# A change to a kernel

A Trainium2 kernel in raw Bass. Each change is traced through the code before it is run; then its result is given, and at the end why.

## The inputs

The reference program's inputs, by name, type and shape:

~~~text
x: float32 [3125, 256]
src: int32 [103125]
dst: int32 [103125]
edge_attr_8: float32 [103125, 8]
edge_weight: float32 [103125]
L0_gnn_Wq: float32 [256, 256]
L0_gnn_Wk: float32 [256, 256]
L0_gnn_Wv: float32 [256, 256]
L0_gnn_Wo: float32 [256, 256]
L0_ffn_router_w1: float32 [256, 128]
L0_ffn_router_b1: float32 [128]
L0_ffn_router_w2: float32 [128, 6]
L0_ffn_router_b2: float32 [6]
L0_ffn_expert_w1: float32 [6, 256, 256]
L0_ffn_expert_b1: float32 [6, 256]
L0_ffn_expert_w2: float32 [6, 256, 256]
L0_ffn_expert_b2: float32 [6, 256]
L0_ffn_expert_w3: float32 [6, 256, 256]
L0_ffn_expert_b3: float32 [6, 256]
L1_gnn_weight: float32 [256, 256]
L1_gnn_attn_l: float32 [4, 64]
L1_gnn_attn_r: float32 [4, 64]
L1_ffn_Wr: float32 [256, 8]
L1_ffn_br: float32 [8]
L1_ffn_W1: float32 [8, 256, 256]
L1_ffn_b1: float32 [8, 256]
L1_ffn_g1: float32 [8, 256]
L1_ffn_be1: float32 [8, 256]
L1_ffn_m1: float32 [8, 256]
L1_ffn_v1: float32 [8, 256]
L1_ffn_W2: float32 [8, 256, 256]
L1_ffn_b2: float32 [8, 256]
L1_ffn_g2: float32 [8, 256]
L1_ffn_be2: float32 [8, 256]
L1_ffn_m2: float32 [8, 256]
L1_ffn_v2: float32 [8, 256]
L1_ffn_Wo: float32 [8, 256, 256]
L1_ffn_bo: float32 [8, 256]
L2_gnn_W: float32 [2, 128, 256]
L2_gnn_b: float32 [2, 128]
L2_gnn_a: float32 [2, 256]
L2_ffn_weight: float32 [256, 256]
L2_ffn_bias: float32 [256]
L3_gnn_W: float32 [256, 256]
L3_gnn_b: float32 [256]
L3_ffn_gamma: float32 [256]
L3_ffn_beta: float32 [256]
L3_ffn_Wr: float32 [256, 8]
L3_ffn_br: float32 [8]
L3_ffn_W1: float32 [8, 256, 512]
L3_ffn_b1: float32 [8, 512]
L3_ffn_W2: float32 [8, 512, 256]
L3_ffn_b2: float32 [8, 256]
~~~

## The kernel

This version passes the check below. Parts that the changes do not touch are left out, as marked.

~~~python
import concourse.bass as bass
from concourse import mybir
from contextlib import ExitStack
fp32 = mybir.dt.float32
i32 = mybir.dt.int32
bf16 = mybir.dt.bfloat16
ALU = mybir.AluOpType
ACT = mybir.ActivationFunctionType
AX = mybir.AxisListType
P = 128
N = 3125
F = 256
E = 103125
TILES = -(-N // P)
NP = TILES * P
GROUP = 5
GROUPS = TILES // GROUP
EPS = 1e-5
class Scope:
    def __init__(self, nc, ctx, name):
        self.nc, self.ctx, self.name, self.sems = nc, ctx, name, []
        ctx.callback(self.clear)
    def sb(self, name, shape, dt=fp32):
        return self.ctx.enter_context(self.nc.sbuf_tensor(f"{self.name}_{name}", shape, dt))
    def ps(self, name, shape, dt=fp32):
        return self.ctx.enter_context(self.nc.psum_tensor(f"{self.name}_{name}", shape, dt))
    def sem(self, name):
        self.sems.append(self.nc.alloc_semaphore(f"{self.name}_{name}"))
        return self.sems[-1]
    def clear(self):
        self.nc.clear_and_free_semaphores(self.sems)
        self.nc.all_engine_barrier()
def rows(dram, g, n):
    return dram[bass.ds(g * n, n), :].rearrange("(t p) d -> p t d", p=P)
def across(vector, n):
    return vector.rearrange("(a n) -> a n", a=1).to_broadcast([P, n])
def rows_at(ap):
    return bass.IndirectOffsetOnAxis(ap=ap, axis=0)
def projection_phase(nc, name, ident_dram, a_dram, w_drams, out_drams, res_dram=None, bias_dram=None,
# ... lines 40 to 44 left out
    with ExitStack() as ctx:
        s = Scope(nc, ctx, name)
        ident = s.sb("ident", [P, P])
        w = s.sb("w", [P, 2, row])
        bias = s.sb("bias", [P, row]) if bias_dram is not None else None
# ... lines 50 to 52 left out
        stats = s.sb("stats", [P, GROUP, 6])
        mv = s.sb("mv", [P, GROUP, 2])
        std = s.sb("std", [P, GROUP])
        rstd = s.sb("rstd", [P, GROUP])
        epsb = s.sb("epsb", [P, 1])
        xn = [s.sb(f"xn{v}", [P, GROUP, F]) for v in range(2)]
        xT = [s.sb(f"xT{v}", [P, GROUP, 2, P]) for v in range(2)]
        prod = s.sb("prod", [P, F]) if dots else None
        og = [s.sb(f"og{v}", [P, GROUP, row]) for v in range(2)]
        tp = s.ps("tp", [P, 3 * 512])
        po = [s.ps(f"po{i}", [P, 1024]) for i in range(2)]
        const_loaded = s.sem("const_loaded")
        folded = s.sem("folded")
        eps_set = s.sem("eps_set")
        a_loaded = [s.sem(f"a_loaded{g}") for g in range(GROUPS)]
        res_loaded = s.sem("res_loaded")
        var_ready = s.sem("var_ready")
        std_ready = s.sem("std_ready")
        xn_ready = s.sem("xn_ready")
        turned = s.sem("turned")
        xT_ready = s.sem("xT_ready")
        product_ready = s.sem("product_ready")
        tile_out = s.sem("tile_out")
        stored = [s.sem(f"stored{v}") for v in range(2)]
# ... lines 77 to 79 left out
        def tiles_of(g):
            return slice(g * GROUP, (g + 1) * GROUP)
        with nc.Block() as block:
            @block.sync
            def _(sp):
                def load(g):
                    if not normalize:
                        sp.dma_start(a[:, tiles_of(g), :], rows(a_dram, g, GROUP * P)).then_inc(a_loaded[g], 16)
                load(0)
                sp.dma_start(ident[:], ident_dram).then_inc(const_loaded, 16)
                at = 0
                for m in w_drams:
                    sp.dma_start(w[:, :, at:at + m.shape[1]], m.rearrange("(k p) n -> p k n", p=P))\
                        .then_inc(const_loaded, 16)
                    at += m.shape[1]
                for v, (vec, _) in zip(dotv, dots):
                    sp.dma_start(v[:], across(vec, F)).then_inc(const_loaded, 16)
                if bias is not None:
                    sp.dma_start(bias[:, 0:nout], across(bias_dram, nout)).then_inc(const_loaded, 16)
                for g in range(1, GROUPS):
                    load(g)
                if own_res:
                    sp.dma_start(res[:], res_dram.rearrange("(t p) d -> p t d", p=P)).then_inc(res_loaded, 16)
                for g in range(GROUPS):
                    sp.wait_ge(tile_out, GROUP * g + GROUP)
                    at = 0
                    for o in out_drams:
                        sp.dma_start(rows(o, g, GROUP * P), og[g % 2][:, :, at:at + o.shape[1]]).then_inc(stored[g % 2], 16)
                        at += o.shape[1]
                for v in range(2):
                    sp.wait_ge(stored[v], 16 * len(out_drams) * len(range(v, GROUPS, 2)))
            @block.gpsimd
            def _(pool):
                pool.memset(epsb[:], EPS).then_inc(eps_set, 1)
                if gather_rows:
                    gather_rows(pool)
                if add_more:
                    add_more(pool)
            @block.scalar
            def _(act):
                act.wait_ge(eps_set, 1)
                for g in range(GROUPS):
                    if not normalize:
                        act.wait_ge(var_ready, g + 1)
                        act.activation(std[:], mv[:, :, 1], ACT.Sqrt, bias=epsb[:, 0:1]).then_inc(std_ready, 1)
                    act.wait_ge(turned, g + 1)
                    if g >= 2:
                        act.wait_ge(product_ready, GROUP * (g - 1))
                    act.activation(xT[g % 2][:].rearrange("p t k n -> p (t k n)"), tp[:, 0:2 * GROUP * P],
                                   ACT.Copy).then_inc(xT_ready, 1)
            @block.tensor
            def _(pe):
                def turn(g):
                    pe.wait_ge(xn_ready, g + 1)
                    if g >= 1:
                        pe.wait_ge(xT_ready, g)
                    for t in range(GROUP):
                        for k in range(2):
                            c = (t * 2 + k) * P
                            last = nc.tensor.transpose(tp[:, c:c + P], xn[g % 2][:, t, k * P:(k + 1) * P], ident[:])
                    last.then_inc(turned, 1)
                def product(g, t):
                    at = g * GROUP + t
                    if at >= 2:
                        pe.wait_ge(tile_out, at - 1)
                    for n0, n1 in cuts:
                        for k in range(2):
                            last = nc.tensor.matmul(po[at % 2][:, n0:n1], xT[g % 2][:, t, k, :], w[:, k, n0:n1],
                                                    start=(k == 0), stop=(k == 1))
                    last.then_inc(product_ready, 1)
                pe.wait_ge(const_loaded, 16 * n_const)
                turn(0)
                if dots:
                    pe.wait_ge(folded, 1)
                for g in range(GROUPS):
                    pe.wait_ge(xT_ready, g + 1)
                    product(g, 0)
                    product(g, 1)
                    if g + 1 < GROUPS:
                        turn(g + 1)
                    for t in range(2, GROUP):
                        product(g, t)
            @block.vector
            def _(dve):
                def fold():
                    at = nout
                    for v, (_, heads) in zip(dotv, dots):
                        for of in [w[:, k, :] for k in range(2)] + ([bias] if bias is not None else []):
# ... lines 168 to 174 left out
                def measure(g):
                    dve.wait_ge(a_loaded[g], 16)
                    for t in range(GROUP):
                        dve.bn_stats(stats[:, t, :], a[:, g * GROUP + t, :])
                    dve.drain()
                    for t in range(GROUP):
                        last = dve.bn_aggr(mv[:, t, :], stats[:, t, :])
                    last.then_inc(var_ready, 1)
                def scale(g):
                    if g >= 2:
                        dve.wait_ge(turned, g - 1)
                    if normalize:
                        normalize_group(dve, g, xn[g % 2], xn_ready)
                        return
                    dve.wait_ge(std_ready, g + 1)
                    dve.reciprocal(rstd[:], std[:])
                    dve.drain()
                    for t in range(GROUP):
                        last = dve.tensor_scalar(xn[g % 2][:, t, :], a[:, g * GROUP + t, :], mv[:, t, 0:1], rstd[:, t:t + 1],
                                                 ALU.subtract, ALU.mult)
                    last.then_inc(xn_ready, 1)
                def take(g, t):
                    at = g * GROUP + t
                    dve.wait_ge(product_ready, at + 1)
                    if t == 0 and g >= 2:
                        dve.wait_ge(stored[g % 2], 16 * len(out_drams) * (g // 2))
                    src, to = po[at % 2][:, 0:row], og[g % 2][:, t, :]
                    if bias is None and res is not None and res_dram is not None:
                        dve.tensor_tensor(to, src, res[:, at, :], ALU.add).then_inc(tile_out, 1)
                    elif bias is None:
                        dve.tensor_copy(to, src).then_inc(tile_out, 1)
                    elif res_dram is not None:
                        dve.tensor_tensor(to, src, bias[:], ALU.add)
                        dve.drain()
                        dve.tensor_tensor(to, to, res[:, at, :], ALU.add).then_inc(tile_out, 1)
                    else:
                        dve.tensor_tensor(to, src, bias[:], ALU.add).then_inc(tile_out, 1)
                if not normalize:
                    measure(0)
                    scale(0)
                else:
                    scale(0)
                dve.wait_ge(const_loaded, 16 * n_const)
                if dots:
                    fold()
                if own_res:
                    dve.wait_ge(res_loaded, 16)
                for g in range(GROUPS):
                    if g + 1 < GROUPS and not normalize:
                        measure(g + 1)
                    take(g, 0)
                    if g + 1 < GROUPS:
                        scale(g + 1)
                    for t in range(1, GROUP):
# ... lines 229 to 234 stand in the diff
    deep = w2 is not None
    KC = 2 if deep else MB
    halves = [(0, 3), (3, GROUP)]
    routed = len(router) == 4
    with ExitStack() as ctx:
        s = Scope(nc, ctx, name)
        ident = s.sb("ident", [P, P])
        wa = s.sb("wa", [P, Ex, 2, H])
        wb = s.sb("wb", [P, Ex, 2, F]) if deep else None
        wc = s.sb("wc", [P, Ex, KC, F])
        bc = s.sb("bc", [Ex, F])
        if routed:
            rw1 = s.sb("rw1", [P, 2, P])
            rb1 = s.sb("rb1", [P, 1])
            rw2 = s.sb("rw2", [P, Ex])
            rh = s.sb("rh", [P, GROUP * P])
        else:
            rw = s.sb("rw", [P, 2, Ex])
        rb = s.sb("rb", [P, Ex])
        sizes = [MB] + [2] * deep
        hb = [s.sb(f"hb{i}", [P, Ex, m]) for i, m in enumerate(sizes)]
        hs = [s.sb(f"hs{i}", [P, Ex, m]) if len(act) == 6 else None for i, (m, act) in enumerate(zip(sizes, hidden_act))]
        bn = [[s.sb(f"bn{i}{j}", [P, Ex, m]) for j in range(4)] if len(act) == 6 else None
              for i, (m, act) in enumerate(zip(sizes, hidden_act))]
# ... lines 259 to 261 left out
        epsb = s.sb("epsb", [P, 2])
        x = s.sb("x", [P, GROUP, F])
        stats = s.sb("stats", [P, GROUP, 6])
        mv = s.sb("mv", [P, GROUP, 2])
        std = s.sb("std", [P, GROUP])
        rstd = s.sb("rstd", [P, GROUP])
        xn = s.sb("xn", [P, GROUP, F])
        xT = s.sb("xT", [P, 2, GROUP * P])
# ... lines 270 to 274 left out
        before = s.sb("before", [P, Ex, Ex])
# ... lines 276 to 288 left out
        pA = s.ps("pA", [P, 4, 512])
        pC = s.ps("pC", [P, 3 * 512])
        pR = s.ps("pR", [P, 512])
        const_loaded = s.sem("const_loaded")
# ... lines 293 to 297 left out
        x_loaded = s.sem("x_loaded")
        var_ready = s.sem("var_ready")
        std_ready = s.sem("std_ready")
        xn_ready = s.sem("xn_ready")
        turned = s.sem("turned")
        xT_ready = s.sem("xT_ready")
# ... lines 304 to 317 left out
        stored = s.sem("stored")
# ... lines 319 to 325 left out
        loads = [(ident[:], ident_dram)]
# ... lines 327 to 335 left out
        loads += [(rb[:], across(router[-1], Ex))]
        if inner_norm:
            loads += [(gamma[:], across(inner_norm[0], F)), (beta[:], across(inner_norm[1], F))]
# ... lines 339 to 344 left out
        with nc.Block() as block:
            @block.sync
            def _(sp):
                sp.dma_start(x[:], rows(x_dram, 0, GROUP * P)).then_inc(x_loaded, 16)
                for to, of in loads:
                    sp.dma_start(to, of, allow_slow_non_contiguous=True).then_inc(const_loaded, 16)
                for to, of in feature_loads:
                    sp.dma_start(to, of, allow_slow_non_contiguous=True).then_inc(features_loaded, 16)
                for g in range(1, GROUPS):
                    sp.wait_ge(xn_ready, norms * g)
                    sp.dma_start(x[:], rows(x_dram, g, GROUP * P)).then_inc(x_loaded, 16)
                    for to, of in weight_loads[g - 1::GROUPS - 1]:
                        sp.dma_start(to, of).then_inc(weights_loaded, 16)
                sp.wait_ge(xn_ready, norms * GROUPS)
                sp.dma_start(x[:], rows(x_dram, 0, GROUP * P)).then_inc(x_loaded, 16)
                with sp.Fori(0, GROUPS - 1) as g:
                    sp.wait_ge(base_added, BANKS * g + BANKS)
                    sp.dma_start(x[:], rows(x_dram, g + 1, GROUP * P)).then_inc(x_loaded, 16)
                    sp.wait_ge(combined, OUT * g + (OUT + 1))
                    sp.dma_start(rows(out_dram, g, GROUP * P), acc[:]).then_inc(stored, 16)
                sp.wait_ge(combined, OUT * GROUPS + 1)
                sp.dma_start(rows(out_dram, GROUPS - 1, GROUP * P), acc[:]).then_inc(stored, 16)
                sp.wait_ge(stored, 16 * GROUPS + 16)
            @block.gpsimd
            def _(pool):
                pool.memset(epsb[:, 0:1], EPS)
                pool.memset(epsb[:, 1:2], 1e-3)
                pool.iota(steps[:], [[-1, Ex], [1, Ex]], base=0, channel_multiplier=0)
                pool.drain().then_inc(pool_set, 1)
                for sem in (logits_ready, xT_ready, turned, hidden_ready, combined):
                    pool.sem_inc(sem, 1)
                pool.sem_inc(stored, 16)
            @block.scalar
            def _(act):
                act.wait_ge(pool_set, 1)
                act.wait_ge(const_loaded, 16 * len(loads))
                if n_bn:
                    act.wait_ge(features_loaded, 16 * len(feature_loads))
                for b in bn:
                    if b is not None:
                        act.activation(b[3][:], b[3][:], ACT.Sqrt, bias=epsb[:, 1:2]).then_inc(bn_std, 1)
                if n_bn:
                    act.wait_ge(bn_ready, 1)
                with act.Fori(0, GROUPS) as g:
                    for i in range(norms):
                        act.wait_ge(var_ready, norms * g + i + 1)
                        act.activation(std[:], mv[:, :, 1], ACT.Sqrt, bias=epsb[:, 0:1]).then_inc(std_ready, 1)
                    act.wait_ge(turned, g + 2)
# ... lines 393 to 398 left out
                    last.then_inc(xT_ready, 1)
                    if routed:
                        for i, (t0, t1) in enumerate(halves):
                            act.wait_ge(router_hidden, 2 * g + i + 1)
                            act.activation(rh[:, t0 * P:t1 * P], pA[:, i, 0:(t1 - t0) * P], ACT.Relu,
                                           bias=rb1[:, 0:1]).then_inc(router_act, 1)
# ... lines 405 to 408 left out
                with act.Fori(0, GROUPS) as g:
                    j = 0
                    for e in range(Ex):
                        for layer, m_n in enumerate(sizes):
                            to = (h1, h2)[layer]
                            for t0, t1 in halves:
                                for m in range(m_n):
                                    act.wait_ge(hidden_product, HID * g + j + 1)
                                    scale = hs[layer][:, e, m:m + 1] if hs[layer] is not None else 1.0
                                    act.activation(to[:, m, t0 * P:t1 * P], pA[:, j % 4, 0:(t1 - t0) * P],
                                                   hidden_act[layer][0], bias=hb[layer][:, e, m:m + 1],
                                                   scale=scale).then_inc(hidden_ready, 1)
                                    j += 1
            @block.tensor
            def _(pe):
                pe.wait_ge(const_loaded, 16 * len(loads))
                with pe.Fori(0, GROUPS) as g:
                    pe.wait_ge(xn_ready, norms * g + norms)
                    pe.wait_ge(xT_ready, g + 1)
# ... lines 428 to 431 left out
                    last.then_inc(turned, 1)
                    pe.wait_ge(xT_ready, g + 2)
# ... lines 434 to 495 left out
            def _(dve):
                dve.wait_ge(const_loaded, 16 * len(loads))
# ... lines 498 to 516 left out
                with dve.Fori(0, GROUPS) as g:
                    dve.wait_ge(x_loaded, 16 * g + 16)
                    dve.wait_ge(turned, g + 1)
# ... lines 520 to 600 left out
PAIR = 2 * P
REGION = NP + PAIR
SLABS = 3
ROW = F + 4
TARGET_ROW, CHOICE, AHEAD, SHARE = F, F + 1, F + 2, F + 3
def sparse_moe_phase(nc, name, ident_dram, before_dram, x_dram, out_dram, sorted_dram, router, gate, w1, act_1, b1,
                     w2, b2, w3, b3, inner_norm=None, slab=None):
    Ex, _, H = w1.shape
    MB = H // P
# ... lines 610 to 612 left out
    BLOCKS = TILES + Ex
# ... lines 614 to 616 left out
    with ExitStack() as ctx:
        s = Scope(nc, ctx, name)
        ident = s.sb("ident", [P, P])
        earlier = s.sb("earlier", [P, P])
# ... lines 621 to 623 left out
        if slab:
            hw_dram, weight_slabs, slab_bias = slab
            hw = s.sb("hw", [P, TILES, F])
# ... lines 627 to 646 left out
        epsb = s.sb("epsb", [P, 1])
        zero = s.sb("zero", [P, ROW])
        x = s.sb("x", [P, TILES, F])
        xn = s.sb("xn", [P, TILES, ROW])
        stats = s.sb("stats", [P, GROUP, 6])
        mv = s.sb("mv", [P, GROUP, 2])
        std = s.sb("std", [P, GROUP])
        rstd = s.sb("rstd", [P, GROUP])
# ... lines 655 to 664 left out
        both = s.sb("both", [P, GROUP, Ex])
# ... lines 666 to 689 left out
        xs = s.sb("xs", [P, 2, ROW])
        xT = s.sb("xT", [P, 2, PAIR])
# ... lines 692 to 709 left out
        x_loaded = [s.sem(f"x_loaded{g}") for g in range(GROUPS)]
        const_loaded = s.sem("const_loaded")
# ... lines 712 to 725 left out
        var_ready = s.sem("var_ready")
        std_ready = s.sem("std_ready")
        xn_ready = s.sem("xn_ready")
        turned = s.sem("turned")
        xT_ready = s.sem("xT_ready")
# ... lines 731 to 764 left out
        def tiles_of(g):
            return slice(g * GROUP, (g + 1) * GROUP)
        def blocks_of(eng, run, loaded=None):
            for e in range(Ex):
# ... lines 769 to 771 left out
                first = eng.value_load(first_block[0:1, e:e + 1], min_val=0, max_val=BLOCKS - 1)
# ... lines 773 to 777 left out
        with nc.Block() as block:
# ... lines 779 to 874 left out
            def _(act):
# ... lines 876 to 881 left out
                for step in range(GROUPS + 1):
# ... lines 883 to 888 left out
                    if step < GROUPS:
# ... lines 890 to 895 left out
                        if routed:
                            for i, (t0, t1) in enumerate(((0, 3), (3, GROUP))):
                                act.wait_ge(router_hidden, 2 * step + i + 1)
                                act.activation(rh[:, t0 * P:t1 * P], pA[i][:, 0:(t1 - t0) * P], ACT.Relu,
                                               bias=rb1[:, 0:1]).then_inc(router_act, 1)
# ... lines 901 to 904 left out
                def run(e, b):
                    for j in range(HID):
                        act.wait_ge(hidden_product, b * HID + (j + 1))
                        if j < MB:
                            to, bias = h1[:, j, :], ha[:, e, j:j + 1]
                        else:
                            to, bias = h2[:, j - MB, :], hb[:, e, j - MB:j - MB + 1]
# ... lines 912 to 914 left out
            def _(pe):
# ... lines 916 to 985 left out
                def turn():
                    for a in range(2):
                        for k in range(2):
                            c = k * PAIR + a * P
                            last = nc.tensor.transpose(pX[:, c:c + P], xs[:, a, k * P:(k + 1) * P], ident[:])
                    last.then_inc(xs_turned, 1)
# ... lines 992 to 1020 left out
            def _(dve):
# ... lines 1022 to 1025 left out
                def norm(g):
                    dve.wait_ge(x_loaded[g], 16)
                    for i in range(norms):
# ... lines 1029 to 1041 left out
                        if i == 1:
                            dve.drain()
                            every = [P, GROUP, F]
                            mine = xn[:, tiles_of(g), 0:F]
# ... lines 1046 to 1051 left out
                def choose(g):
                    mine = tiles_of(g)
# ... lines 1054 to 1103 left out
                def put(g):
                    mine = tiles_of(g)
# ... lines 1106 to 1197 left out
                def copy_turned(b):
                    dve.wait_ge(xs_turned, b + 2)
                    dve.tensor_copy(xT[:].rearrange("p k n -> p (k n)"), pX[:, 0:2 * PAIR]).then_inc(xs_ready, 1)
                    dve.tensor_copy(side[:], xs[:, :, F:ROW]).then_inc(xs_read, 1)
                    dve.drain()
# ... lines 1203 to 1208 left out
                def weigh(e):
                    number_of = side[:, :, TARGET_ROW - F]
# ... lines 1211 to 1260 left out
BUCKETS = P
# ... lines 1262 to 1265 left out
EDGE = 1 + HEADS
BIG = 1e30
SCALE = float(HD) ** 0.5
ALL_BODIES = TILES * MAIN + 2 * SETS + SETS
# ... lines 1270 to 1286 left out
        mine = slice(g * GROUP, (g + 1) * GROUP)
# ... lines 1288 to 1293 left out
        bias = edges[:].bitcast(fp32)[:, mine, :, 1:EDGE]
# ... lines 1295 to 1298 left out
def front_phase(nc, name, a, ends_dram, keys_dram, order_dram, perm, counts, natural, place, main_bodies, edges, kv_dram,
                q_dram):
    with ExitStack() as ctx:
        s = Scope(nc, ctx, name)
        before = s.sb("before", [P, P])
# ... lines 1304 to 1325 left out
        mine = s.sb("mine", [P, BUCKETS])
# ... lines 1327 to 1337 left out
        ident = s.sb("ident", [P, P])
        w = s.sb("w", [P, 2, 3 * F])
        rows_in = [s.sb(f"rows_in{v}", [P, GROUP, F]) for v in range(2)]
        stats = s.sb("stats", [P, GROUP, 6])
        mv = s.sb("mv", [P, GROUP, 2])
        std = s.sb("std", [P, GROUP])
        rstd = s.sb("rstd", [P, GROUP])
        epsb = s.sb("epsb", [P, 1])
        xn = [s.sb(f"xn{v}", [P, GROUP, F]) for v in range(2)]
        xT = [s.sb(f"xT{v}", [P, GROUP, 2, P]) for v in range(2)]
# ... lines 1348 to 1350 left out
        tp = s.ps("tp", [P, 3 * 512])
        po = [s.ps(f"po{v}", [P, 1024]) for v in range(2)]
# ... lines 1353 to 1367 left out
        const_loaded = s.sem("const_loaded")
        rows_loaded = [s.sem(f"rows_loaded{g}") for g in range(GROUPS)]
        var_ready = s.sem("var_ready")
        std_ready = s.sem("std_ready")
        xn_ready = s.sem("xn_ready")
        turned = s.sem("turned")
        xT_ready = s.sem("xT_ready")
        product_ready = s.sem("product_ready")
        tile_out = s.sem("tile_out")
        stored = [s.sem(f"stored{v}") for v in range(2)]
        gather_edges, mark_unused = find_edges(nc, s, perm, a["edges"], edges)
        def tiles_of(g):
            return slice(g * GROUP, (g + 1) * GROUP)
        with nc.Block() as block:
            @block.sync
            def _(sp):
                sp.dma_start(ends[:], across(ends_dram, EDGE_ROWS)).then_inc(ends_loaded, 16)
                def load(g):
                    sp.dma_start(rows_in[g % 2][:], rows(a["x"], g, GROUP * P)).then_inc(rows_loaded[g], 16)
                load(0)
                sp.dma_start(ident[:], a["ident"]).then_inc(const_loaded, 16)
                for at, m in enumerate((a["L0_gnn_Wk"], a["L0_gnn_Wv"], a["L0_gnn_Wq"])):
                    sp.dma_start(w[:, :, at * F:(at + 1) * F], m.rearrange("(k p) n -> p k n", p=P)).then_inc(const_loaded, 16)
                load(1)
                sp.dma_start(before[:], a["before"]).then_inc(before_loaded, 16)
                for g in range(2, GROUPS):
                    sp.wait_ge(xn_ready, g - 1)
                    load(g)
                sp.wait_ge(scattered, 16 * TILES)
                sp.dma_start(perm[:, 0:TILES, :], order_dram.rearrange("(k p) c -> p k c", p=P)).then_inc(perm_loaded, 16)
# ... lines 1398 to 1427 left out
                def deviate(g):
                    act.wait_ge(var_ready, g + 1)
                    act.activation(std[:], mv[:, :, 1], ACT.Sqrt, bias=epsb[:, 0:1]).then_inc(std_ready, 1)
                def copy_turned(g):
                    act.wait_ge(turned, g + 1)
                    if g >= 2:
                        act.wait_ge(product_ready, GROUP * (g - 1))
                    act.activation(xT[g % 2][:].rearrange("p t k n -> p (t k n)"), tp[:, 0:2 * GROUP * P],
                                   ACT.Copy).then_inc(xT_ready, 1)
# ... lines 1437 to 1466 left out
                def turn(g):
                    pe.wait_ge(xn_ready, g + 1)
                    if g >= 1:
                        pe.wait_ge(xT_ready, g)
                    for t in range(GROUP):
                        for k in range(2):
                            c = (t * 2 + k) * P
                            last = nc.tensor.transpose(tp[:, c:c + P], xn[g % 2][:, t, k * P:(k + 1) * P], ident[:])
                    last.then_inc(turned, 1)
                def product(g, t):
                    at = g * GROUP + t
                    if at >= 2:
                        pe.wait_ge(tile_out, at - 1)
                    for n0, n1 in ((0, 512), (512, 3 * F)):
                        for k in range(2):
                            last = nc.tensor.matmul(po[at % 2][:, n0:n1], xT[g % 2][:, t, k, :], w[:, k, n0:n1],
                                                    start=(k == 0), stop=(k == 1))
                    last.then_inc(product_ready, 1)
# ... lines 1485 to 1511 left out
            def _(dve):
                def measure(g):
                    dve.wait_ge(rows_loaded[g], 16)
                    for t in range(GROUP):
                        dve.bn_stats(stats[:, t, :], rows_in[g % 2][:, t, :])
                    dve.drain()
                    for t in range(GROUP):
                        last = dve.bn_aggr(mv[:, t, :], stats[:, t, :])
                    last.then_inc(var_ready, 1)
                def scale(g):
                    if g >= 2:
                        dve.wait_ge(turned, g - 1)
                    dve.wait_ge(std_ready, g + 1)
                    dve.reciprocal(rstd[:], std[:])
                    dve.drain()
                    for t in range(GROUP):
                        last = dve.tensor_scalar(xn[g % 2][:, t, :], rows_in[g % 2][:, t, :], mv[:, t, 0:1], rstd[:, t:t + 1],
                                                 ALU.subtract, ALU.mult)
                    last.then_inc(xn_ready, 1)
                    dve.drain()
# ... lines 1532 to 1638 left out
def attention_phase(nc, name, a, perm, main_bodies, edges, kv_dram, q_dram, state_dram):
    with ExitStack() as ctx:
# ... lines 1641 to 1651 left out
        ident = s.sb("ident", [P, P])
# ... lines 1653 to 1658 left out
        turn = s.sb("turn", [P, ALL_BODIES])
        first = s.sb("first", [P, ALL_BODIES])
# ... lines 1661 to 1666 left out
        const_loaded = s.sem("const_loaded")
# ... lines 1668 to 1681 left out
        stored = s.sem("stored")
        all_stored = s.sem("all_stored")
        bias = edges[:].bitcast(fp32).rearrange("p t s c -> p (t s) c")
# ... lines 1685 to 1689 left out
            def _(sp):
                sp.dma_start(ident[:], a["ident"]).then_inc(const_loaded, 16)
                sp.wait_ge(plan_ready, 1)
                with sp.Fori(0, group_count(sp)) as g:
                    for k in range(SETS):
                        b = g * SETS + k
                        t = sp.value_load(tile_of[0:1, bass.ds(b, 1)], min_val=0, max_val=TILES)
                        sp.wait_ge(out_ready, b + 3)
                        sp.wait_ge(stored, 16 * b + 32)
                        sp.dma_start(state_dram[bass.ds(t * P, P), :], out[k % 2][:]).then_inc(stored, 16)
                sp.wait_ge(stored, group_count(sp) * (16 * SETS) + 32)
                sp.sem_inc(all_stored, 1)
# ... lines 1702 to 1760 left out
            def _(pe):
                pe.wait_ge(const_loaded, 16)
                pe.wait_ge(plan_ready, 1)
                with pe.Fori(0, group_count(pe)) as g:
                    for k in range(SETS):
                        b, v = g * SETS + k, k % 2
                        pe.wait_ge(messages_ready, b + 1)
                        pe.wait_ge(out_ready, b + 1)
                        for r in range(R + 1):
                            last = nc.tensor.matmul(p_msg[v][:, 0:MSG], ident[:],
                                                    msg[v][:, r].rearrange("p h d -> p (h d)"),
                                                    start=(r == 0), stop=(r == R))
                        last.then_inc(summed, 1)
# ... lines 1774 to 1833 left out
def overflow_phase(nc, name, perm, counts, edges_dram, kv_dram, q_dram, state_dram):
    with ExitStack() as ctx:
# ... lines 1836 to 1842 left out
        taken = s.sb("taken", [P, 1])
# ... lines 1844 to 1859 left out
        stored = s.sem("stored")
# ... lines 1861 to 1895 left out
            def _(act):
                def tile(t, n, base):
                    with act.Fori(0, n * R) as i:
                        at = base * R + i + 1
                        act.wait_ge(shifted, at)
                        act.activation(weight[:].rearrange("p a h -> p (a h)"), score[:].rearrange("p a h -> p (a h)"),
                                       ACT.Exp).then_inc(weight_ready, 1)
                slots(act, tile)
# ... lines 1904 to 2021 left out
def table_phase(nc, name, a, slots, count_rows, weight_slabs, xt_dram, left, right_rows):
# ... lines 2023 to 2029 left out
    with ExitStack() as ctx:
        s = Scope(nc, ctx, name)
        ident = s.sb("ident", [P, P])
# ... lines 2033 to 2036 left out
        second = s.sb("second", [P, 1])
# ... lines 2038 to 2051 left out
        const_loaded = s.sem("const_loaded")
# ... lines 2053 to 2088 left out
            def _(pool):
                pool.iota(iota[:], [[1, P]], base=0, channel_multiplier=0, allow_small_or_imprecise_dtypes=True)
                pool.drain().then_inc(pool_set, 1)
                pool.sem_inc(pairs_summed, AHEAD)
                pool.sem_inc(row_read, 1)
                pool.sem_inc(row_stored, 16)
                pool.sem_inc(slab_stored, 32)
                pool.wait_ge(at_loaded, 32)
                for k in range(TILES):
                    for to, at in ((left, left_at), (right_rows, right_at)):
                        pool.indirect_dma_start(out=to[:, k, :], out_offset=None, in_=xt_dram,
                                                in_offset=rows_at(at[:, k:k + 1])).then_inc(neighbours_loaded, 16)
                pool.wait_ge(neighbours_loaded, 32 * TILES)
# ... lines 2102 to 2182 left out
def spill_phase(nc, name, perm, counts, src_dram, weight_dram, count_table, weight_table):
    with ExitStack() as ctx:
# ... lines 2185 to 2196 left out
        taken = s.sb("taken", [P, 1])
# ... lines 2198 to 2282 left out
def edge_phase(nc, name, rows_dram, cells_of, x_dram, out_dram, numbers_dram):
# ... lines 2284 to 2288 left out
    BLOCKS = -(-TILES // PASSES)
# ... lines 2290 to 2292 left out
    with ExitStack() as ctx:
# ... lines 2294 to 2317 left out
        x_loaded = s.sem("x_loaded")
# ... lines 2319 to 2327 left out
        stored = s.sem("stored")
        def rows_of(dram, b0, b1):
            return dram[b0 * P:b1 * P, :].rearrange("(k p) n -> p k n", p=P)
        with nc.Block() as block:
            @block.sync
            def _(sp):
# ... lines 2334 to 2343 left out
                for n, (b0, b1) in enumerate(passes):
                    if n > 0:
                        sp.wait_ge(out_ready, n)
                        sp.dma_start(rows_of(out_dram, *passes[n - 1]), x[:, 0:passes[n - 1][1] - passes[n - 1][0], :])\
                            .then_inc(stored, 16)
                        sp.wait_ge(stored, 16 * n)
                    sp.dma_start(x[:, 0:b1 - b0, :], rows_of(x_dram, b0, b1)).then_inc(x_loaded, 16)
                sp.wait_ge(out_ready, PASSES)
                sp.dma_start(rows_of(out_dram, *passes[-1]), x[:, 0:passes[-1][1] - passes[-1][0], :]).then_inc(stored, 16)
                sp.wait_ge(stored, 16 * PASSES)
            @block.gpsimd
            def _(pool):
                pool.memset(zero[:], 0.0)
                pool.drain().then_inc(zero_set, 1)
                for k in range(GROUP):
                    pool.sem_inc(cell_used[k], 1)
                pool.sem_inc(exps_used, 2)
                pool.sem_inc(edge_used, 2)
            @block.scalar
            def _(act):
                act.wait_ge(rows_loaded, 16)
                act.activation(fade[:], h[:, :, F + HEADS:F + 2 * HEADS], ACT.Exp, scale=-0.2).then_inc(fade_ready, 1)
                act.wait_ge(rows_ready, 1)
                for n, (b0, b1) in enumerate(passes):
                    w = (b1 - b0) * P
                    with act.Fori(0, GROUPS) as g:
                        for k in range(GROUP):
# ... lines 2371 to 2374 left out
                            for v in range(HEADS):
                                act.wait_ge(exps_used, (g * GROUP + (n * TILES + k)) * HEADS + (v + 1))
                                act.activation(steep[v][:, 0:w], number[:, v, b0 * P:b1 * P], ACT.Exp, scale=-0.8,
                                               bias=minus[:, bass.ds(g * GROUP + k, 1), v]).then_inc(exps_ready, 1)
# ... lines 2379 to 2407 left out
            def _(dve):
# ... lines 2409 to 2417 left out
                for n, (b0, b1) in enumerate(passes):
# ... lines 2419 to 2432 left out
                    dve.wait_ge(x_loaded, 16 * (n + 1))
# ... lines 2434 to 2459 left out
def mix_phase(nc, name, left, right, x_dram, out_dram):
    HEADS = 4
    HD = F // HEADS
    with ExitStack() as ctx:
        s = Scope(nc, ctx, name)
# ... lines 2465 to 2470 left out
        x_loaded = [s.sem(f"x_loaded{g}") for g in range(GROUPS)]
# ... lines 2472 to 2474 left out
        stored = s.sem("stored")
        with nc.Block() as block:
            @block.sync
            def _(sp):
                for g in range(GROUPS):
                    sp.dma_start(x[:, g * GROUP:(g + 1) * GROUP, :], rows(x_dram, g, GROUP * P)).then_inc(x_loaded[g], 16)
                for g in range(GROUPS):
                    sp.wait_ge(out_ready, g + 1)
                    sp.dma_start(out_dram[g * GROUP * P:(g + 1) * GROUP * P, :].rearrange("(k p) n -> p k n", p=P),
                                 x[:, g * GROUP:(g + 1) * GROUP, :]).then_inc(stored, 16)
                sp.wait_ge(stored, 16 * GROUPS)
            @block.scalar
            def _(act):
                for g in range(GROUPS):
                    t = slice(g * GROUP, (g + 1) * GROUP)
                    act.wait_ge(shifted, g + 1)
                    act.activation(alpha[:, t, :], score[:, t, :], ACT.Exp).then_inc(exp_ready, 1)
            @block.vector
            def _(dve):
                for g in range(GROUPS):
                    t = slice(g * GROUP, (g + 1) * GROUP)
                    def by_tile(v):
                        return v.rearrange("p (t a) -> p t a", a=1).to_broadcast([P, GROUP, HEADS])
# ... lines 2498 to 2503 left out
                    dve.tensor_tensor(score[:, t, :], score[:, t, :], by_tile(top[:, t]), ALU.subtract).then_inc(shifted, 1)
# ... lines 2505 to 2507 left out
                    dve.reciprocal(top[:, t], top[:, t])
# ... lines 2509 to 2511 left out
                    dve.tensor_tensor(mixed[:].rearrange("p t (h d) -> p t h d", h=HEADS),
                                      right[:, t, 0:F].rearrange("p t (h d) -> p t h d", h=HEADS),
                                      alpha[:, t, :].rearrange("p t (h a) -> p t h a", a=1).to_broadcast([P, GROUP, HEADS, HD]),
# ... lines 2515 to 2518 left out
                    dve.wait_ge(x_loaded[g], 16)
                    xh = x[:, t, :].rearrange("p t (h d) -> p t h d", h=HEADS)
                    dve.tensor_tensor(xh, xh, mean[:].rearrange("p t (a d) -> p t a d", a=1).to_broadcast([P, GROUP, HEADS, HD]),
                                      ALU.add).then_inc(out_ready, 1)
def build_program(nc, a, out):
    def dram(name, shape, dt=fp32):
        return nc.dram_tensor(name, shape, dt, kind="Internal").ap()
    ident = a["ident"]
# ... lines 2527 to 2529 left out
    xs = [a["x"]] + [dram(f"x{i}", (NP, F)) for i in range(1, 7)]
# ... lines 2531 to 2533 left out
    hw = dram("hw", (NP, F))
# ... lines 2535 to 2539 left out
    with nc.sbuf_tensor("perm", [P, ALL_TILES, 4], i32) as perm, \
            nc.sbuf_tensor("counts", [1, ALL_TILES * 2], i32) as counts, \
            nc.sbuf_tensor("main_bodies", [P, TILES], fp32) as main_bodies, \
            nc.sbuf_tensor("place", [P, TILES], i32) as place, \
            nc.sbuf_tensor("natural", [P, TILES, 2], i32) as natural:
        with nc.sbuf_tensor("edges", [P, TILES, SLOTS, EDGE], i32) as edges:
            front_phase(nc, "front", a, a["dst_ends"], a["dst_key"], order, perm, counts, natural, place, main_bodies, edges,
                        kv, q)
            attention_phase(nc, "gnn0", a, perm, main_bodies, edges, kv, q, state)
        overflow_phase(nc, "over", perm, counts, a["edges"], kv, q, state)
        projection_phase(nc, "wo", ident, None, [a["L0_gnn_Wo"]], [xs[1]], res_dram=xs[0],
                         normalize=lambda s, loaded: own_rows(nc, s, loaded, state, place, natural))
        ffn0(nc, a, xs[1], xs[2], by_expert)
        with nc.sbuf_tensor("left", [P, TILES, F + 8], fp32) as left, \
                nc.sbuf_tensor("right", [P, TILES, F + 8], fp32) as right:
            with nc.sbuf_tensor("slots", [P, 3, SLOT_TILES, SLOTS], fp32) as slots:
                projection_phase(nc, "xt", ident, xs[2], [a["L1_gnn_weight"]], [xt],
                                 dots=((a["L1_gnn_attn_l"], 4), (a["L1_gnn_attn_r"], 4)),
                                 beside=lambda s: find_slots(nc, s, natural, a["links"], slots))
                table_phase(nc, "tables", a, slots, count_rows, weight_slabs, xt, left, right)
            spill_phase(nc, "spill", perm, counts, a["src"], a["edge_weight"], count_table, weight_table)
            mix_phase(nc, "gnn1", left, right, xs[2], xs[3])
        ffn1(nc, a, xs[3], xs[4])
# ... lines 2563 to 2571 stand in the diff
    a = {k: np.asarray(v) for k, v in inputs.items()}
    def padded(v, n, value=0):
        return np.concatenate([v, np.full((n - v.shape[0],) + v.shape[1:], value, v.dtype)])
    spare = E + 2 * P
    a["x"] = padded(a["x"], NP)
    a["dst_key"] = padded(a["dst"], EDGE_ROWS * P, 4095).reshape(EDGE_ROWS, P)
    a["dst_ends"] = a["dst_key"][:, P - 1]
    for k in ("src", "dst", "edge_weight"):
        a[k] = padded(a[k].reshape(E, 1), spare)
    attributes = np.ascontiguousarray(a.pop("edge_attr_8"))
    a["edges"] = np.concatenate([a["src"], padded(attributes.view(np.int32), spare)], axis=1)
    a["links"] = np.concatenate([a["src"], a["edge_weight"].view(np.int32)], axis=1)
    for k in ("q", "k", "v", "o"):
        a[f"L0_gnn_W{k}"] = a[f"L0_gnn_W{k}"].T
    a["L1_gnn_attn_l"] = a["L1_gnn_attn_l"].reshape(F)
    a["L1_gnn_attn_r"] = a["L1_gnn_attn_r"].reshape(F)
    a["L2_gnn_W"] = a["L2_gnn_W"].reshape(F, F).T
    a["L2_gnn_b"] = a["L2_gnn_b"].reshape(F)
    vectors = a.pop("L2_gnn_a")
    a["L2_gnn_a_src"] = vectors[:, :F // 2].reshape(F)
    a["L2_gnn_a_dst"] = vectors[:, F // 2:].reshape(F)
    a["L2_ffn_weight"] = a["L2_ffn_weight"].T
# ... lines 2594 to 2596 left out
    a["ident"] = np.eye(P, dtype=np.float32)
    a["before"] = np.triu(np.ones((P, P), np.float32), 1)
    return {k: np.ascontiguousarray(v) for k, v in a.items()}
def kernel(**inputs):
# ... lines 2601 to 2609 left out
    result = run_bass_kernel_spmd(nc, [arrays], core_ids=[0])
    return result.results[0]["out_x"][:N]
~~~

## The check

Each version is built for the chip and then run in the instruction-level simulator with its race detector on. The run must end, and the outputs must be finite and agree with the reference within bounds. A version can fail by a data race, a semaphore race, a deadlock, NaN or inf, wrong values, a read of memory that it has not written, or a refusal by the build. The simulator fills memory that was never written with NaN and refuses most reads of bytes that still belong to an earlier tile. The race detector takes semaphore waits and drains, with what follows from them, as order. Queue order serves between TensorE's matmuls and transposes, except in the row-tile case below; on another engine it does not order a compute instruction's write after an earlier compute instruction's read, whatever the distance. It also counts as data races, when nothing orders them, two engines on one PSUM bank and 32-partition quadrant, reads included; two matmuls from different row tiles of one tiling mode into one bank and quadrant; and two Pool instructions in which different Q7 cores both read or both write the same 16 partitions, the cores being counted from each operand's start partition. A wait on an engine's compute instruction covers its earlier compute instructions. Most reads of SBUF or PSUM bytes last written under another tensor's name are refused, padding included.

## Change 1, to the kernel above

~~~diff
--- before.py
+++ after.py
@@ -229,6 +229,170 @@
                         take(g, t)
                     if vector_group:
                         vector_group(dve, g)
+def chain_phase(nc, name, ident_dram, x_dram, w_dram, bias_dram, mid_dram, next_w_dram, out_dram):
+    STEPS = ("first", "second")
+    with ExitStack() as ctx:
+        s = Scope(nc, ctx, name)
+        ident = s.sb("ident", [P, P])
+        w = [s.sb(f"w_{n}", [P, 2, F]) for n in STEPS]
+        bias = s.sb("bias", [P, F])
+        x = s.sb("x", [P, TILES, F])
+        mid = s.sb("mid", [P, TILES, F])
+        result = s.sb("result", [P, TILES, F])
+        stats = s.sb("stats", [P, GROUP, 6])
+        mv = s.sb("mv", [P, GROUP, 2])
+        std = s.sb("std", [P, GROUP])
+        rstd = s.sb("rstd", [P, GROUP])
+        epsb = s.sb("epsb", [P, 1])
+        xn = [s.sb(f"xn_{n}", [P, GROUP, F]) for n in STEPS]
+        xT = [s.sb(f"xT_{n}", [P, GROUP, 2, P]) for n in STEPS]
+        tp = [s.ps(f"tp_{n}", [P, 3 * 512]) for n in STEPS]
+        po = [s.ps(f"po_{n}", [P, 512]) for n in STEPS]
+        const_loaded = s.sem("const_loaded")
+        eps_set = s.sem("eps_set")
+        x_loaded = [s.sem(f"x_loaded{g}") for g in range(GROUPS)]
+        var_ready = s.sem("var_ready")
+        std_ready = s.sem("std_ready")
+        xn_ready = [s.sem(f"xn_ready_{n}") for n in STEPS]
+        turned = [s.sem(f"turned_{n}") for n in STEPS]
+        xT_ready = [s.sem(f"xT_ready_{n}") for n in STEPS]
+        product_ready = [s.sem(f"product_ready_{n}") for n in STEPS]
+        taken = [s.sem(f"taken_{n}") for n in STEPS]
+        stored = s.sem("stored")
+        def tiles_of(g):
+            return slice(g * GROUP, (g + 1) * GROUP)
+        def sequence():
+            yield 0, 0
+            for g in range(GROUPS):
+                if g + 1 < GROUPS:
+                    yield 0, g + 1
+                yield 1, g
+        number_of = {step: i + 1 for i, step in enumerate(sequence())}
+        with nc.Block() as block:
+            @block.sync
+            def _(sp):
+                sp.dma_start(x[:, tiles_of(0), :], rows(x_dram, 0, GROUP * P)).then_inc(x_loaded[0], 16)
+                sp.dma_start(ident[:], ident_dram).then_inc(const_loaded, 16)
+                sp.dma_start(w[0][:], w_dram.rearrange("(k p) n -> p k n", p=P)).then_inc(const_loaded, 16)
+                sp.dma_start(bias[:], across(bias_dram, F)).then_inc(const_loaded, 16)
+                sp.dma_start(w[1][:], next_w_dram.rearrange("(k p) n -> p k n", p=P)).then_inc(const_loaded, 16)
+                for g in range(1, GROUPS):
+                    sp.dma_start(x[:, tiles_of(g), :], rows(x_dram, g, GROUP * P)).then_inc(x_loaded[g], 16)
+                for g in range(GROUPS):
+                    sp.wait_ge(taken[0], GROUP * g + GROUP)
+                    sp.dma_start(rows(mid_dram, g, GROUP * P), mid[:, tiles_of(g), :]).then_inc(stored, 16)
+                    if g > 0:
+                        sp.wait_ge(taken[1], GROUP * g)
+                        sp.dma_start(rows(out_dram, g - 1, GROUP * P), result[:, tiles_of(g - 1), :]).then_inc(stored, 16)
+                sp.wait_ge(taken[1], GROUP * GROUPS)
+                sp.dma_start(rows(out_dram, GROUPS - 1, GROUP * P), result[:, tiles_of(GROUPS - 1), :]).then_inc(stored, 16)
+                sp.wait_ge(stored, 16 * 2 * GROUPS)
+            @block.gpsimd
+            def _(pool):
+                pool.memset(epsb[:], EPS).then_inc(eps_set, 1)
+            @block.scalar
+            def _(act):
+                def deviate(n, g):
+                    act.wait_ge(var_ready, number_of[n, g])
+                    act.activation(std[:], mv[:, :, 1], ACT.Sqrt, bias=epsb[:, 0:1]).then_inc(std_ready, 1)
+                def copy_turned(n, g):
+                    act.wait_ge(turned[n], g + 1)
+                    if g >= 1:
+                        act.wait_ge(product_ready[n], GROUP * g)
+                    act.activation(xT[n][:].rearrange("p t k n -> p (t k n)"), tp[n][:, 0:2 * GROUP * P],
+                                   ACT.Copy).then_inc(xT_ready[n], 1)
+                def take_second(g):
+                    for t in range(GROUP):
+                        at = g * GROUP + t
+                        act.wait_ge(product_ready[1], at + 1)
+                        act.activation(result[:, at, :], po[1][:, 0:F] if at % 2 == 0 else po[1][:, F:2 * F],
+                                       ACT.Copy).then_inc(taken[1], 1)
+                act.wait_ge(eps_set, 1)
+                deviate(0, 0)
+                copy_turned(0, 0)
+                for g in range(GROUPS):
+                    if g + 1 < GROUPS:
+                        deviate(0, g + 1)
+                        copy_turned(0, g + 1)
+                    deviate(1, g)
+                    copy_turned(1, g)
+                    take_second(g)
+            @block.tensor
+            def _(pe):
+                def turn(n, g):
+                    pe.wait_ge(xn_ready[n], g + 1)
+                    if g >= 1:
+                        pe.wait_ge(xT_ready[n], g)
+                    for t in range(GROUP):
+                        for k in range(2):
+                            c = (t * 2 + k) * P
+                            last = nc.tensor.transpose(tp[n][:, c:c + P], xn[n][:, t, k * P:(k + 1) * P], ident[:])
+                    last.then_inc(turned[n], 1)
+                def product(n, g):
+                    pe.wait_ge(xT_ready[n], g + 1)
+                    for t in range(GROUP):
+                        at = g * GROUP + t
+                        if at >= 2:
+                            pe.wait_ge(taken[n], at - 1)
+                        c = at % 2 * F
+                        for k in range(2):
+                            last = nc.tensor.matmul(po[n][:, c:c + F], xT[n][:, t, k, :], w[n][:, k, :],
+                                                    start=(k == 0), stop=(k == 1))
+                        last.then_inc(product_ready[n], 1)
+                pe.wait_ge(const_loaded, 64)
+                turn(0, 0)
+                for g in range(GROUPS):
+                    product(0, g)
+                    if g + 1 < GROUPS:
+                        turn(0, g + 1)
+                    turn(1, g)
+                    product(1, g)
+            @block.vector
+            def _(dve):
+                def measure(n, g):
+                    if n == 0:
+                        dve.wait_ge(x_loaded[g], 16)
+                    for t in range(GROUP):
+                        dve.bn_stats(stats[:, t, :], (x, mid)[n][:, g * GROUP + t, :])
+                    dve.drain()
+                    for t in range(GROUP):
+                        last = dve.bn_aggr(mv[:, t, :], stats[:, t, :])
+                    last.then_inc(var_ready, 1)
+                def scale(n, g):
+                    if g >= 1:
+                        dve.wait_ge(turned[n], g)
+                    dve.wait_ge(std_ready, number_of[n, g])
+                    dve.reciprocal(rstd[:], std[:])
+                    dve.drain()
+                    for t in range(GROUP):
+                        last = dve.tensor_scalar(xn[n][:, t, :], (x, mid)[n][:, g * GROUP + t, :], mv[:, t, 0:1],
+                                                 rstd[:, t:t + 1], ALU.subtract, ALU.mult)
+                    last.then_inc(xn_ready[n], 1)
+                    dve.drain()
+                def take_first(g, t):
+                    at = g * GROUP + t
+                    dve.wait_ge(product_ready[0], at + 1)
+                    c = at % 2 * F
+                    dve.tensor_tensor(mid[:, at, :], po[0][:, c:c + F], x[:, at, :], ALU.add).then_inc(taken[0], 1)
+                def add_bias(g):
+                    mine = x[:, tiles_of(g), :]
+                    dve.tensor_tensor(mine, mine, bias[:].rearrange("p (a n) -> p a n", a=1).to_broadcast([P, GROUP, F]), ALU.add)
+                    dve.drain()
+                measure(0, 0)
+                scale(0, 0)
+                dve.wait_ge(const_loaded, 64)
+                add_bias(0)
+                for g in range(GROUPS):
+                    if g + 1 < GROUPS:
+                        measure(0, g + 1)
+                    for t in range(GROUP):
+                        take_first(g, t)
+                    dve.drain()
+                    if g + 1 < GROUPS:
+                        scale(0, g + 1)
+                        add_bias(g + 1)
+                    measure(1, g)
+                    scale(1, g)
 def moe_phase(nc, name, ident_dram, x_dram, out_dram, router, gate, w1, hidden_act, w2, w3, b3, inner_norm=None):
     Ex, _, H = w1.shape
     MB = H // P
@@ -2563,9 +2727,7 @@
         projection_phase(nc, "h", ident, xs[4], [a["L2_gnn_W"]], [h], bias_dram=a["L2_gnn_b"],
                          dots=((a["L2_gnn_a_src"], 2), (a["L2_gnn_a_dst"], 2)))
         edge_phase(nc, "gnn2", h, count_rows, xs[4], xs[5], numbers)
-        projection_phase(nc, "ffn2", ident, xs[5], [a["L2_ffn_weight"]], [xs[6]], res_dram=xs[5],
-                         bias_dram=a["L2_ffn_bias"])
-        projection_phase(nc, "hw", ident, xs[6], [a["L3_gnn_W"]], [hw])
+        chain_phase(nc, "mid", ident, xs[5], a["L2_ffn_weight"], a["L2_ffn_bias"], xs[6], a["L3_gnn_W"], hw)
     ffn3(nc, a, xs[6], (hw, weight_slabs, a["L3_gnn_b"]), out, by_expert)
 def lay_out(inputs):
     import numpy as np
~~~

### Trace

1. The diff, hunk by hunk.
   - Hunk 1 adds `chain_phase`. It allocates SBUF (`x`, `mid`, `result` of [P, 25, 256]; pairs of `w`, `xn`, `xT`; `bias`, `stats`, `mv`, `std`, `rstd`, `epsb`, `ident`), PSUM `tp` twice at [P, 1536] and `po` twice at [P, 512], and new semaphores. It adds programs for five engines.
   - Hunk 2 replaces the `ffn2` and `hw` calls of `projection_phase` with one `chain_phase`, from `xs[5]` to `xs[6]` and `hw`.

2. Space. `TILES` is 25, so each of `x`, `mid`, `result` takes 25 * 256 * 4 = 25600 bytes per partition, 76800 in all. `w` adds 4096, `xn` 10240, `xT` 10240, `bias` 1024, and the rest is about 1 KiB. That is near 103 KB, well under about 208 KiB, with only small printed tensors of `build_program` open around it. PSUM: each `tp` is 6144 bytes, three banks, and each `po` is 2048 bytes, one bank. The sum is 3 + 3 + 1 + 1 = 8 banks, exactly full. No build refusal follows from this.

3. Operand legality. Each matmul writes 256 fp32 columns inside one bank. Transposes write 128 columns at c = 0..1152, and 128 divides 512, so none crosses a bank. VectorE's `tensor_tensor` in `take_first` has one PSUM input, `po[0]`, and one SBUF input. ScalarE reads `po[1]` and writes SBUF. Gpsimd touches only `epsb`. The operands are legal.

4. Does the semaphore arithmetic of the normalisation close? `sequence()` yields (0,0), (0,1), (1,0), (0,2), (1,1), ..., (0,4), (1,3), (1,4), so `number_of` is 1, 2, 3, 4, 5, ..., 8, 9, 10. DVE runs `measure(0,0)`, `measure(0,1)`, `measure(1,0)`, `measure(0,2)` and so on, the same order. ACT runs `deviate(0,0)`, `deviate(0,1)`, `deviate(1,0)`, also the same. At the end g = 4 has only (1,4), number 10, on both. The counts match.

5. Can the engines block each other? First trip: PE `turn(0,0)` waits for `xn_ready[0]` of 1, given by `scale(0,0)`. `product(0,0)` waits for `xT_ready[0]` of 1 and for `taken[0]` of 1, 2, 3 at tiles 2, 3, 4. DVE does `measure(0,1)`, then the takes, then `scale(0,1)`, which needs `std_ready` of 2. ACT gives it in `deviate(0,1)` before blocking in `copy_turned(0,1)`. PE then does `turn(0,1)`, ACT copies it, and DVE reaches `measure(1,0)`. ACT answers with `deviate(1,0)`, and PE does `turn(1,0)` and `product(1,0)`, which ACT drains in `take_second(0)`. A middle trip, g = 2: DVE's `measure(0,3)` needs nothing from PE, and `take_first(2,0)` needs `product_ready[0]` of 11, which PE issues after `product(1,1)`; ACT serves that in `take_second(1)`. Last trip: g = 4 skips the step-0 turn and scale on all three engines. No cycle appears.

6. SBUF reuse. Does `measure(0,1)` overwrite `stats` or `mv` early? DVE has passed `dve.wait_ge(std_ready, number_of[n, g])`, after ACT read `mv` and after the `bn_aggr` whose increment ACT waited on, and `scale` ends with `dve.drain()`. `std` is rewritten only after a later `var_ready`, behind that same drain. `xn[n]` is held by `dve.wait_ge(turned[n], g)`; `xT[n]` by `act.wait_ge(product_ready[n], GROUP * g)`, 5 for g = 1. `tp[n]` is held by `pe.wait_ge(xT_ready[n], g)`. These close.

7. `mid` and `x`. `take_first` writes `mid`, then `dve.drain()` precedes `measure(1, g)`. `add_bias(g + 1)` rewrites `x` after the drain ending `scale(0, g + 1)`, and its own drain precedes the take. `bias` is covered by `dve.wait_ge(const_loaded, 64)`, four DMAs of 16. SP waits for `taken[0]` of 5g + 5 before storing `mid`. `stored` is waited on only at its full total of 160, from ten DMAs. All ordered.

8. Now `po`. Who accesses the one bank of `po[0]`, and what separates them? PE: `c = at % 2 * F`, so tile 0 goes to columns 0:256 and tile 1 to 256:512 of the same 2 KiB bank, all 128 partitions. The only guard is `if at >= 2: pe.wait_ge(taken[n], at - 1)`. Tile 0's last matmul raises `product_ready[0]` to 1. DVE's `dve.wait_ge(product_ready[0], at + 1)` with at = 0 then passes, and it reads `po[0][:, 0:256]`. PE goes to tile 1 with no wait and writes `po[0][:, 256:512]`.

9. Does anything order that pair indirectly? The read needs only the tile 0 increment, and the tile 1 matmuls wait on nothing DVE does afterwards. Nothing does. The Trainium skill's PSUM page says that a TensorE write and a VectorE read of one bank and quadrant at once raise a collision even on disjoint columns. The columns being apart therefore does not help.

10. A middle tile: at = 7 waits for `taken[0]` of 6, so tiles 0 to 5 are read, while tile 6 may still be under DVE's read in columns 0:256 as tile 7 is written to 256:512. The last, at = 24, waits for 23, leaving tile 23 open. The overlap repeats at every tile.

11. `po[1]` has the same shape: ACT reads tile `at` in `take_second` after `product_ready[1]` of at + 1 while PE writes tile at + 1 into the other half. The untouched `projection_phase` alternates `po[at % 2]`, each of two banks, so its at - 1 guard suffices there; with halves of one bank it would have to be one tile stricter.

12. Do the start flags corrupt values? `start=(k == 0)` clears the bank's bits, not its data, and the earlier tile's group is already complete, with nothing more to accumulate. Values are not at risk from that.

13. Weighing. Build space, counts, SBUF reuse and deadlock close. The one fault is the missing order between a PE write and a DVE (later ACT) read on one bank and quadrant, present from tiles 0 and 1 of the first group and at every later pair. The forecast is a data race as a PSUM bank conflict, met first at `take_first(0, 0)` against the matmuls of tile 1.

Verdict before the run: it fails with a data race (chance of passing: 4 in 100).

### Result

The version failed with a data race.

~~~text
PsumBankConflict: PSUM bank conflict (core 0): DVE READ(mid_po_first) and the earlier PE WRITE(mid_po_first) both use PSUM bank 6, partitions 0-31, and nothing orders them: the earlier instruction is PE instruction #6917 and engine DVE is only synchronized with PE instructions through #6915.
Prior Instruction I-11124 :  PE Matmult out=[dt.float32@mid_po_first_set+256:[[512, 128], [1, 256]]] in=[dt.float32@mid_w_first_set+256:[[512, 128], [1, 256]], dt.float32@mid_xT_first_set+384:[[1280, 128], [1, 128]]] start_tensor_calc=False stop_tensor_calc=True tile_size=(128, 128) tile_position=(0, 0)  update:S[mid_product_ready_first]++1
Current Instruction I-11422 : DVE TensorTensor wait:S[mid_product_ready_first]>=1 out=[dt.float32@mid_mid_set:[[6400, 128], [1, 256]]] in=[dt.float32@mid_po_first_set:[[512, 128], [1, 256]], dt.float32@mid_x_set:[[6400, 128], [1, 256]]] op=AluOpType.add  update:S[mid_taken_first]++1
~~~

## Trying a fix

Step 8 found it: PE #6917 is tile 1's k = 1 matmul at `mid_po_first_set+256`; the DVE read is tile 0's take, whose wait for 1 covers PE through #6915. Every tile, in both `po`, must wait for `at` takes.

~~~diff
--- before.py
+++ after.py
@@ -333,6 +333,6 @@
                     for t in range(GROUP):
                         at = g * GROUP + t
-                        if at >= 2:
-                            pe.wait_ge(taken[n], at - 1)
+                        if at >= 1:
+                            pe.wait_ge(taken[n], at)
                         c = at % 2 * F
                         for k in range(2):
~~~

Tile `at` is now written only after all `at` earlier takes, so one bank never has a writer and a reader at once, for DVE on `po[0]` and ACT on `po[1]`. The risk is a deadlock from the tighter wait: each take needs only its own product, already issued, and a new group's first tile waits for takes that need nothing later. No space or total changes. A hidden second fault remains possible, though the SBUF reuse closes on recount. Chance of passing: 92 in 100.

The patched version passed the check.

The pass confirms the stricter wait for the DVE takes of `po[0]` and the ACT takes of `po[1]`, as well as the deadlock recount; the patched version was not run on a chip. It cures the fault, giving up the overlap of tile `at`'s matmuls with the take of tile `at - 1`. "Every tile, in both `po`, must wait" is too wide: tile 0 needs no wait, and tiles 5, 10, 15 and 20 were already ordered.

## Why change 1 failed

The deciding rule is on the Trainium skill's PSUM page and in the check: accesses of two engines to one bank and quadrant need an order, even on disjoint columns. Before the change, `projection_phase` kept alternate tiles in separate `po` tensors of two banks each, so its `at - 1` guard was enough. A run on a chip would go wrong if the accesses overlap in time: that page reports `PSUM_COLLISION` and wrong read data.

The trace in hindsight. The forecast was right. Step 8 decided it, and step 9 added the rule on columns. The recounts hold: 3 + 3 + 1 + 1 = 8 banks, `number_of` up to 10, `stored` 160, at = 7 waiting for 6, at = 24 waiting for 23.

One claim is too wide: step 10 says that the overlap repeats at every tile, and step 13 says at every later pair. It does not repeat across a group border. Before tile 5 of `po[0]`, PE has passed `turn(0, 1)`, whose `xn_ready[0]` of 2 comes from `scale(0, 1)`, after DVE's take of tile 4 and a drain. For `po[1]`, `product(1, 1)` waits for `xT_ready[1]` of 2, which ACT raises after `take_second(0)`. The unordered pairs are those inside one group.

The first result settles the DVE pair of tiles 0 and 1. The ScalarE pair on `po[1]` in step 11 follows from the same code, but the message does not name it. The patched version orders both with one wait in `product`, the one tile stricter that step 11 asks for, so no run tested the ScalarE pair alone.

To carry over. When a double buffer moves from separate PSUM banks to halves of one bank, recheck the reuse wait by bank and quadrant: a wait for tile `at - 2` no longer protects the reader of tile `at - 1`.
